# A change to a kernel

A Trainium2 kernel in raw Bass. Each change is traced through the code before it is run; then its result is given, and at the end why.

## The inputs

From the reference program:

~~~python
kernel_name = 'mk_sandwich_d2_jaxref_r8_a6d8a6'
~~~

The reference program's inputs, by name, type and shape:

~~~text
L0_attn_x: float32 [2, 512, 512]
L0_attn_wq: float32 [512, 512]
L0_attn_wk: float32 [512, 512]
L0_attn_wv: float32 [512, 512]
L0_attn_wo: float32 [512, 512]
L0_ffn_gate_w: float32 [1376, 512]
L0_ffn_up_w: float32 [1376, 512]
L0_ffn_down_w: float32 [512, 1376]
L0_ffn_gate_a: float32 [16, 512]
L0_ffn_gate_b: float32 [1376, 16]
L0_ffn_up_a: float32 [16, 512]
L0_ffn_up_b: float32 [1376, 16]
L0_ffn_down_a: float32 [16, 1376]
L0_ffn_down_b: float32 [512, 16]
L1_attn_Win: float32 [64, 512]
L1_attn_bin: float32 [64]
L1_attn_ln1_w: float32 [4, 64]
L1_attn_ln1_b: float32 [4, 64]
L1_attn_phz_re: float32 [4, 64]
L1_attn_phz_im: float32 [4, 64]
L1_attn_lc_re: float32 [4, 64]
L1_attn_lc_im: float32 [4, 64]
L1_attn_sc_lin: float32 [4, 64]
L1_attn_ln2_w: float32 [4, 64]
L1_attn_ln2_b: float32 [4, 64]
L1_attn_W1: float32 [4, 256, 64]
L1_attn_b1: float32 [4, 256]
L1_attn_W2: float32 [4, 64, 256]
L1_attn_b2: float32 [4, 64]
L1_attn_lnl_w: float32 [64]
L1_attn_lnl_b: float32 [64]
L1_attn_Wout: float32 [512, 64]
L1_attn_bout: float32 [512]
L1_ffn_w1: int32 [5504, 64]
L1_ffn_s1: float32 [11008]
L1_ffn_w2: int32 [5504, 64]
L1_ffn_s2: float32 [11008]
L1_ffn_w3: int32 [5504, 64]
L1_ffn_s3: float32 [11008]
~~~

## The kernel

This version passes the check below. Parts that the changes do not touch are left out, as marked.

~~~python
from contextlib import ExitStack
import concourse.bass as bass
from concourse import mybir
F32 = mybir.dt.float32
F32R = mybir.dt.float32r
BF16 = mybir.dt.bfloat16
I32 = mybir.dt.int32
ALU = mybir.AluOpType
ACT = mybir.ActivationFunctionType
AX_X = mybir.AxisListType.X
P = 128
B, S, D = 2, 512, 512
N = B * S
NT = N // P
TB = S // P
KD = D // P
H, HD = 32, 16
NPAIR = H // 2
F = 1376
HT = [(k * P, min(P, F - k * P)) for k in range((F + P - 1) // P)]
GROUPS = [(0, 6), (6, 11)]
RING = 7
RANK = 16
GROUP4 = 64
C = 64
DEPTH, DFF = 4, 256
EPS = 1e-5
TURN_LOW, TURN_HIGH = 32, 16
def sandwich(nc, a, out):
    es = ExitStack()
    sems = {}
    def sem(name):
        if name not in sems:
            sems[name] = es.enter_context(nc.semaphore(name))
        return sems[name]
    def sb(ctx, name, shape, dt=F32):
        return ctx.enter_context(nc.sbuf_tensor(name, shape, dt))
    with es:
        psum = es.enter_context(nc.psum_tensor("psum", [P, 8, 512], F32))
        bank = [psum[:, i, :] for i in range(8)]
        PAIRS = [(b, p) for b in range(B) for p in range(NPAIR)]
# ... lines 42 to 80 left out
        with ExitStack() as sub:
# ... lines 82 to 85 left out
            LORA = [(rows, slice(c * (F + D), (c + 1) * (F + D))) for c, rows in enumerate((112, 48))]
# ... lines 87 to 95 left out
                side_gu = sb(ff, "side_gu", [112, F + D], F32R)
                side_d = sb(ff, "side_d", [107, F + D], F32R)
                wgu_raw = sb(ff, "wgu_raw", [P, 4, KD, P])
                wd_raw = sb(ff, "wd_raw", [P, 2, D])
                wgu_hi = sb(ff, "wgu_hi", [P, 4, KD, P], F32R)
                wgu_lo = sb(ff, "wgu_lo", [P, 4, KD, P], F32R)
                with ExitStack() as rest:
                    wd_hi = sb(rest, "wd_hi", [P, RING, D], F32R)
                    wd_lo = sb(rest, "wd_lo", [P, RING, D], F32R)
                    h_hi = sb(rest, "h_hi", [P, RING, N], F32R)
                    h_lo = sb(rest, "h_lo", [P, RING, N], F32R)
                    sg = sb(rest, "sg", [P, 2, D])
                    hf = sb(rest, "hf", [P, 2, D])
# ... lines 109 to 129 left out
        ONE, TWO, TURN, FLIP, SPREAD, PV, PLACE = range(7)
        NPR = len(PAIRS)
        PERIODS = []
# ... lines 133 to 139 left out
        RINGED = [e for e in PERIODS if e[0] in (ONE, TWO, TURN, FLIP, SPREAD)]
# ... lines 141 to 145 left out
        def pair_of_banks(e):
            return psum[:, 2 * ring[e]:2 * ring[e] + 2, :]
        COMBOS = ((0, 0), (0, 1), (1, 0))
        XT_LAG = 4
        XT = (xt_hi, xt_lo)
        def k_stack(g):
            return w_hi[:, 1 + g % 3 // 2, 2 + g % 3 % 2, :]
        def q_stack(g):
            return (w_hi, w_lo)[g % 2][:, 2, 3, :]
        def q_less_max(g):
            return w_lo[:, 1, 2 + g % 2, :]
        def turn(l):
            return turns[:, l, :, :]
        def hid(m):
            return HT[m][1]
        @block.sync
        def _(sp):
# ... lines 163 to 213 left out
        def _(pool):
            pool_steps = [0]
            def link(ins):
                pool_steps[0] += 1
                ins.then_inc(sem("pool_step"), 1)
                pool.wait_ge(sem("pool_step"), pool_steps[0])
            def inv_std(n, t, stats, done):
                pool.wait_ge(sem(stats), t + 1)
                link(nc.gpsimd.tensor_scalar(ve[:, n, t:t + 1], mv[:, n, t, 1:2], EPS, None, ALU.add))
                nc.gpsimd.tensor_tensor(rstd[:, n, t:t + 1], ve[:, n, t:t + 1], neghalf[:, 0:1], ALU.pow).then_inc(sem(done), 1)
            def gu_low(s, m, g):
                r, n = 2 * (m % 2) + g, hid(m)
                pool.wait_ge(sem(f"whi{s}"), 3 * m + g + 1)
                if m >= 2:
                    pool.wait_ge(sem(f"gu{s}"), 2 * (m - 1))
                nc.gpsimd.tensor_tensor(wgu_lo[:, r, :, 0:n], wgu_raw[:, r, :, 0:n],
                                        wgu_hi[:, r, :, 0:n].bitcast(F32), ALU.subtract).then_inc(sem(f"wlo{s}"), 1)
            def norm_out(s):
                for t in range(NT + 2):
                    if t < NT:
                        inv_std(2 * s + 1, t, f"y_stats{s}", f"y_rstd{s}")
                    if 1 <= t <= NT:
                        u = t - 1
                        pool.wait_ge(sem(f"y_norm{s}"), u + 1)
                        nc.gpsimd.tensor_tensor(x[:, u, :], x[:, u, :], y[:, u, :], ALU.add).then_inc(sem(f"x_sum{s}"), 1)
                    if t >= 2 and s < 3:
                        inv_std(2 * s + 2, t - 2, f"x_stats{s + 1}", f"x_rstd{s + 1}")
                    if s in (0, 2) and t == NT:
                        for g in range(2):
                            gu_low(s + 1, 0, g)
            nc.gpsimd.memset(epst[:, :], EPS).then_inc(sem("eps_set"), 1)
            nc.gpsimd.memset(v[:, :, :], 1.0).then_inc(sem("v_ones"), 1)
            pool.wait_ge(sem("consts_in"), 9 * 16)
            for t in range(NT):
                inv_std(0, t, "x_stats0", "x_rstd0")
            for t in range(NT):
                for j in range(2):
                    u = 2 * t + j
                    pool.wait_ge(sem("rotated"), u + 1)
                    nc.gpsimd.tensor_tensor(qk[:, j, t, :], rot_c[:, j, :], rot_s[:, j, :], ALU.add).then_inc(sem("qk_ready"), 1)
            norm_out(0)
            def ffn(s):
                for v_ in range(len(HT) + 1):
                    if v_ < len(HT):
                        m, n = v_, hid(v_)
                        if m:
                            for g in range(2):
                                gu_low(s, m, g)
                        pool.wait_ge(sem(f"whi{s}"), 3 * m + 3)
                        if m >= RING:
                            pool.wait_ge(sem(f"down{s}"), NT)
                        nc.gpsimd.tensor_tensor(wd_lo[0:n, m % RING, :], wd_raw[0:n, m % 2, :],
                                                wd_hi[0:n, m % RING, :].bitcast(F32), ALU.subtract).then_inc(sem(f"wlo{s}"), 1)
                    if v_ >= 1:
                        m, n = v_ - 1, hid(v_ - 1)
                        for hf_ in range(2):
                            u = 2 * m + hf_
                            pool.wait_ge(sem(f"h_hi{s}"), u + 1)
                            if m >= RING:
                                pool.wait_ge(sem(f"down{s}"), NT)
                            nc.gpsimd.tensor_tensor(h_lo[0:n, m % RING, hf_ * 512:hf_ * 512 + 512], hf[0:n, u % 2, :],
                                                    h_hi[0:n, m % RING, hf_ * 512:hf_ * 512 + 512].bitcast(F32),
                                                    ALU.subtract).then_inc(sem(f"h_lo{s}"), 1)
                    if s == 1 and v_ == 1:
                        pool.wait_ge(sem("p_sq"), 1)
                        nc.gpsimd.tensor_tensor(pw[:, 1, :], pw[:, 0, :], neghalf[:, 0:4], ALU.pow).then_inc(sem("p_inv"), 1)
            ffn(1)
            norm_out(1)
            for l in range(DEPTH):
                pool.wait_ge(sem("mix_silu"), l + 1)
                nc.gpsimd.tensor_tensor(wk[:, 4, :], wk[:, 2, :], turn(l)[:, 1, :], ALU.mult).then_inc(sem("sin_mod"), 1)
                pool.wait_ge(sem("sin_scan"), l + 1)
                nc.gpsimd.tensor_tensor(wk[:, 8, :], wk[:, 6, :], turn(l)[:, 1, :], ALU.mult).then_inc(sem("sin_demod"), 1)
                if l == 0:
                    pool.wait_ge(sem("side_in3"), 32)
                    nc.gpsimd.tensor_copy(scale_hi[:, :], scale_gu[:, 0:F]).then_inc(sem("side_hi3"), 1)
                    nc.gpsimd.tensor_copy(side_gu[0:48, F:F + D], scale_gu[:, F:F + D]).then_inc(sem("side_hi3"), 1)
                elif l == 1:
                    nc.gpsimd.tensor_copy(side_d[:, 0:F + D // 2], scale_d[:, :]).then_inc(sem("side_hi3"), 1)
            norm_out(2)
            ffn(3)
            norm_out(3)
        @block.scalar
        def _(act):
            def xt_tile(s, t):
                if 0 <= t < NT:
                    act.wait_ge(sem(f"xt_psum{s}"), t + 1)
                    nc.scalar.activation(xt_hi[:, :, t * P:(t + 1) * P], bank[6 + t % 2][:, :].rearrange("p (k n) -> p k n", k=KD),
                                         ACT.Copy).then_inc(sem(f"xt_hi{s}"), 1)
# ... lines 303 to 339 left out
            def w_high(s, m):
                n = hid(m)
                for g in range(2):
                    r = 2 * (m % 2) + g
                    act.wait_ge(sem(f"wfull{s}"), 3 * m + g + 1)
                    if m >= 2:
                        act.wait_ge(sem(f"gu{s}"), 2 * (m - 1))
                    nc.scalar.activation(wgu_hi[:, r, :, 0:n], wgu_raw[:, r, :, 0:n], ACT.Copy).then_inc(sem(f"whi{s}"), 1)
            for t in range(NT + XT_LAG + 1):
# ... lines 349 to 354 left out
                if t < NT:
# ... lines 356 to 358 left out
                    nc.scalar.activation(o_hi[:, t % 2, :, :], bank[4 + t % 2][:, :].rearrange("p (k n) -> p k n", k=KD),
                                         ACT.Copy).then_inc(sem("o_hi"), 1)
                if 1 <= t <= NT:
                    act.wait_ge(sem("wo_done"), t)
                    nc.scalar.activation(y[:, t - 1, :], bank[(t - 1) % 2][:, :], ACT.Copy).then_inc(sem("y_ready0"), 1)
                xt_tile(1, t - 1 - XT_LAG)
            def ffn(s):
                def wd_high(m):
                    n = hid(m)
                    act.wait_ge(sem(f"wfull{s}"), 3 * m + 3)
                    if m >= RING:
                        act.wait_ge(sem(f"down{s}"), NT)
                    nc.scalar.activation(wd_hi[0:n, m % RING, :], wd_raw[0:n, m % 2, :], ACT.Copy).then_inc(sem(f"whi{s}"), 1)
                def hidden(m):
                    n = hid(m)
                    for hf_ in range(2):
                        u = 2 * m + hf_
                        act.wait_ge(sem(f"gu{s}"), u + 1)
                        if u >= 2:
                            act.wait_ge(sem(f"h_full{s}"), u - 1)
                        nc.scalar.activation(sg[0:n, u % 2, :], bank[2 * (u % 2)][0:n, :], ACT.Silu).then_inc(sem(f"silu{s}"), 1)
                        act.wait_ge(sem(f"h_full{s}"), u + 1)
                        if m >= RING:
                            act.wait_ge(sem(f"down{s}"), NT)
                        nc.scalar.activation(h_hi[0:n, m % RING, hf_ * 512:hf_ * 512 + 512], hf[0:n, u % 2, :],
                                             ACT.Copy).then_inc(sem(f"h_hi{s}"), 1)
                def partial():
                    for t in range(NT):
                        act.wait_ge(sem(f"down{s}"), t + 1)
                        nc.scalar.activation(y[:, t, :], bank[4 + t % 2][:, :], ACT.Copy).then_inc(sem(f"y_part{s}"), 1)
                wd_high(0)
                for m in range(len(HT)):
                    if m + 1 < len(HT):
                        w_high(s, m + 1)
                        if m != GROUPS[0][1]:
                            wd_high(m + 1)
                    hidden(m)
                    if m == GROUPS[0][1]:
                        partial()
                        wd_high(m + 1)
            ffn(1)
            for t in range(NT):
                xt_tile(2, t)
            act.wait_ge(sem("mixer_in"), 144)
            nc.scalar.activation(win_hi[:, :, :], win_raw[:, :, :], ACT.Copy).then_inc(sem("win_hi"), 1)
            act.wait_ge(sem("p_abs"), 1)
            nc.scalar.activation(pw[:, 3, :], pw[:, 2, :], ACT.Tanh).then_inc(sem("decay"), 1)
            act.wait_ge(sem("eps_set"), 1)
            def mix_norm(n):
                act.wait_ge(sem("centred"), n + 1)
                nc.scalar.activation(wk[:, 0, :], bank[0][:, :], ACT.Square).then_inc(sem("mix_sq"), 1)
                act.wait_ge(sem("mix_var"), n + 1)
                nc.scalar.activation(wk[:, 1, :], bank[1][:, :], ACT.Ln, bias=epst[:, 0:1]).then_inc(sem("mix_ln"), 1)
                act.wait_ge(sem("mix_ln"), n + 1)
                nc.scalar.activation(wk[:, 9, :], wk[:, 1, :], ACT.Exp, scale=-0.5).then_inc(sem("mix_rstd"), 1)
# ... lines 414 to 431 left out
        def _(dve):
            dve_steps = [0]
            def link(ins):
                dve_steps[0] += 1
                ins.then_inc(sem("dve_step"), 1)
                dve.wait_ge(sem("dve_step"), dve_steps[0])
            def stats(n, t, src, done):
                link(nc.vector.bn_stats(bnst[:, :], src))
                nc.vector.bn_aggr(mv[:, n, t, :], bnst[:, :]).then_inc(sem(done), 1)
                dve.wait_ge(sem(done), t + 1)
            def norm_x(s, t):
                dve.wait_ge(sem(f"x_rstd{s}"), t + 1)
                if t >= 2:
                    dve.wait_ge(sem(f"xt_psum{s}"), t - 1)
                nc.vector.tensor_scalar(xn[:, t % 2, :], x[:, t, :], mv[:, 2 * s, t, 0:1], rstd[:, 2 * s, t:t + 1],
                                        ALU.subtract, ALU.mult).then_inc(sem(f"xn{s}"), 1)
            def low_xt(s, t):
                dve.wait_ge(sem(f"xt_hi{s}"), t + 1)
                nc.vector.tensor_tensor(xt_lo[:, :, t * P:(t + 1) * P], bank[6 + t % 2][:, :].rearrange("p (k n) -> p k n", k=KD),
                                        xt_hi[:, :, t * P:(t + 1) * P].bitcast(F32), ALU.subtract).then_inc(sem(f"xt_ready{s}"), 1)
            def full(s, m, c):
                n, q = hid(m), 3 * m + c
                dve.wait_ge(sem(f"wraw{s}_{m % 2}"), 48 * (m // 2 + 1))
                if c < 2:
                    r = 2 * (m % 2) + c
                    w, ps = wgu_raw[:, r, :, 0:n], bank[6 + q % 2][:, :].rearrange("p (k n) -> p k n", k=KD)[:, :, 0:n]
                else:
                    w, ps = wd_raw[0:n, m % 2, :], bank[6 + q % 2][0:n, :]
                if s == 1:
                    dve.wait_ge(sem(f"prep{s}"), q + 1)
                    nc.vector.tensor_tensor(w, w, ps, ALU.add).then_inc(sem(f"wfull{s}"), 1)
                    return
                wi = w.bitcast(I32)
                if c < 2:
                    link(nc.vector.tensor_scalar(wi, wi, shifts[:, 4, 0:1], shifts[:, 4, 1:2],
                                                 ALU.logical_shift_left, ALU.arith_shift_right))
                else:
                    for e in range(4):
                        part = wi.rearrange("p (d e) -> p d e", e=4)[:, :, e]
                        ins = nc.vector.tensor_scalar(part, part, shifts[0:n, e, 0:1], shifts[0:n, e, 1:2],
                                                      ALU.logical_shift_left, ALU.arith_shift_right)
                    link(ins)
                dve.wait_ge(sem(f"prep{s}"), q + 1)
                if c < 2:
                    nc.vector.tensor_tensor(w, wi, ps, ALU.mult).then_inc(sem(f"wfull{s}"), 1)
                else:
                    nc.vector.tensor_tensor(w.rearrange("p (e two) -> p two e", two=2), wi.rearrange("p (e two) -> p two e", two=2),
                                            ps.rearrange("p (two e) -> p two e", two=2), ALU.mult).then_inc(sem(f"wfull{s}"), 1)
            def norm_out(s, make_y=None):
                for t in range(NT + XT_LAG):
                    if s == 0 and t in (2, 3):
                        n, cols = LORA[t - 2]
                        raw, hi, dst = lora[0:n, cols], lora_hi[0:n, cols], (side_gu, side_d)[t - 2]
                        dve.wait_ge(sem("side_hi1"), t - 1)
                        for c, cols in enumerate((slice(0, F), slice(F, F + D))):
                            nc.vector.scalar_tensor_tensor(out=dst[0:n, cols], in0=hi[:, cols].bitcast(F32), scalar=low_rows[0:n, c:c + 1],
                                                           in1=raw[:, cols], op0=ALU.mult, op1=ALU.add).then_inc(sem("side_ready1"), 1)
                    if s in (0, 2) and t == XT_LAG:
                        for c in range(3):
                            full(s + 1, 0, c)
                    if t < NT:
                        if make_y:
                            make_y(t)
                        dve.wait_ge(sem(f"y_ready{s}"), t + 1)
                        stats(2 * s + 1, t, y[:, t, :], f"y_stats{s}")
                    if 1 <= t <= NT:
                        dve.wait_ge(sem(f"y_rstd{s}"), t)
                        nc.vector.tensor_scalar(y[:, t - 1, :], y[:, t - 1, :], mv[:, 2 * s + 1, t - 1, 0:1],
                                                rstd[:, 2 * s + 1, t - 1:t], ALU.subtract, ALU.mult).then_inc(sem(f"y_norm{s}"), 1)
                    if s < 3:
                        if 2 <= t <= NT + 1:
                            dve.wait_ge(sem(f"x_sum{s}"), t - 1)
                            stats(2 * s + 2, t - 2, x[:, t - 2, :], f"x_stats{s + 1}")
                        if 3 <= t <= NT + 2:
                            norm_x(s + 1, t - 3)
                        if t >= 4:
                            low_xt(s + 1, t - 4)
# ... lines 509 to 516 left out
            def w_low(j, dst):
                dve.wait_ge(sem("w_split_hi"), j + 1)
                nc.vector.tensor_tensor(w_lo[:, dst, :, :], w_raw[:, :, :], w_hi[:, dst, :, :].bitcast(F32),
                                        ALU.subtract).then_inc(sem("w_split"), 1)
# ... lines 521 to 544 left out
            for e in PERIODS:
# ... lines 546 to 560 left out
                elif what == FLIP:
# ... lines 562 to 565 left out
                    nc.vector.tensor_tensor(y[:, TB * b:TB * b + TB, 4 * HD * n:4 * HD * (n + 1)].rearrange("p i (h d) -> p i h d", h=4),
                                            src[:, :, :, 0:HD], einv[:, g, :, :].unsqueeze(3).to_broadcast([P, TB, 4, HD]),
                                            ALU.mult).then_inc(sem("o_ready"), 1)
                elif what == SPREAD:
                    dve.wait_ge(sem("stack_psum"), g + 1)
                    nc.vector.tensor_copy(q_stack(g), pair_of_banks(e)[:, 0, :]).then_inc(sem("q_stack"), 1)
                elif what == PLACE:
                    dve.wait_ge(sem("placed"), g + 1)
                    nc.vector.tensor_tensor(q_less_max(g), bank[6][:, :], q_stack(g).bitcast(F32), ALU.add).then_inc(sem("q_less_max"), 1)
            def turned_low(t):
                dve.wait_ge(sem("o_hi"), t + 1)
                nc.vector.tensor_tensor(o_lo[:, t % 2, :, :], bank[4 + t % 2][:, :].rearrange("p (k n) -> p k n", k=KD),
                                        o_hi[:, t % 2, :, :].bitcast(F32), ALU.subtract).then_inc(sem("o_split"), 1)
            norm_out(0, turned_low)
            PR, PI, LR, LI = 2, 3, 4, 5
            def complex_mul(dst, ac, as_, bc, bs, t1, t2):
                nc.vector.tensor_tensor(t1, ac, bc, ALU.mult)
                link(nc.vector.tensor_tensor(t2, as_, bs, ALU.mult))
                link(nc.vector.tensor_tensor(dst[0], t1, t2, ALU.subtract))
                nc.vector.tensor_tensor(t1, ac, bs, ALU.mult)
                link(nc.vector.tensor_tensor(t2, as_, bc, ALU.mult))
                link(nc.vector.tensor_tensor(dst[1], t1, t2, ALU.add))
            def phasor_square():
                dve.wait_ge(sem("chan_in"), 16)
                nc.vector.tensor_tensor(pw[:, 4, :], chan[:, PR, :], chan[:, PR, :], ALU.mult)
                link(nc.vector.tensor_tensor(pw[:, 5, :], chan[:, PI, :], chan[:, PI, :], ALU.mult))
                link(nc.vector.tensor_tensor(pw[:, 5, :], pw[:, 4, :], pw[:, 5, :], ALU.add))
                link(nc.vector.tensor_scalar(pw[:, 7, :], pw[:, 5, :], 0.0, None, ALU.is_equal))
                nc.vector.tensor_tensor(pw[:, 0, :], pw[:, 5, :], pw[:, 7, :], ALU.add).then_inc(sem("p_sq"), 1)
            def double(table, n):
                last_c, last_s = (table[:, c, :, n - 1:n].to_broadcast([P, DEPTH, n]) for c in range(2))
                complex_mul([table[:, c, :, n:2 * n] for c in range(2)], table[:, 0, :, 0:n], table[:, 1, :, 0:n], last_c, last_s,
                            turn_tmp[:, 0, :, 0:n], turn_tmp[:, 1, :, 0:n])
            def low_powers():
                dve.wait_ge(sem("p_inv"), 1)
                nc.vector.tensor_tensor(pw[:, 2, :], pw[:, 5, :], pw[:, 1, :], ALU.mult).then_inc(sem("p_abs"), 1)
                nc.vector.tensor_tensor(low_turn[:, 1, :, 0], chan[:, PI, :], pw[:, 1, :], ALU.mult)
                link(nc.vector.tensor_tensor(low_turn[:, 0, :, 0], chan[:, PR, :], pw[:, 1, :], ALU.mult))
                link(nc.vector.tensor_tensor(low_turn[:, 0, :, 0], low_turn[:, 0, :, 0], pw[:, 7, :], ALU.add))
                n = 1
                while n < TURN_LOW:
                    double(low_turn, n)
                    n *= 2
            def high_powers():
                nc.vector.memset(high_turn[:, 0, :, 0:1], 1.0)
                nc.vector.memset(high_turn[:, 1, :, 0:1], 0.0)
                link(nc.vector.tensor_copy(high_turn[:, :, :, 1], low_turn[:, :, :, TURN_LOW - 1]))
                n = 1
                while n < TURN_HIGH:
                    double(high_turn[:, :, :, 1:TURN_HIGH + 1], n)
                    n *= 2
            def full_turn(l, t1, t2):
                grid = [P, TURN_HIGH, TURN_LOW]
                def square(ap):
                    return ap.rearrange("p (i j) -> p i j", j=TURN_LOW)
                low = [low_turn[:, c, l, :].unsqueeze(1).to_broadcast(grid) for c in range(2)]
                high = [high_turn[:, c, l, 0:TURN_HIGH].unsqueeze(2).to_broadcast(grid) for c in range(2)]
                complex_mul([square(turn(l)[:, c, :]) for c in range(2)], low[0], low[1], high[0], high[1], square(t1), square(t2))
            def ffn(s):
                def hidden(m):
                    n = hid(m)
                    for hf_ in range(2):
                        u = 2 * m + hf_
                        dve.wait_ge(sem(f"silu{s}"), u + 1)
                        if u >= 2:
                            dve.wait_ge(sem(f"h_lo{s}"), u - 1)
                        nc.vector.tensor_tensor(hf[0:n, u % 2, :], sg[0:n, u % 2, :], bank[2 * (u % 2) + 1][0:n, :],
                                                ALU.mult).then_inc(sem(f"h_full{s}"), 1)
                for m in range(len(HT)):
                    if m + 1 < len(HT):
                        for c in range(3):
                            full(s, m + 1, c)
                    hidden(m)
                    if s == 1:
                        if m == 0:
                            phasor_square()
                        elif m == 1:
                            low_powers()
                        elif m == 2:
                            high_powers()
                def make_y(t):
                    dve.wait_ge(sem(f"down{s}"), NT + t + 1)
                    dve.wait_ge(sem(f"y_part{s}"), t + 1)
                    nc.vector.tensor_tensor(y[:, t, :], y[:, t, :], bank[4 + t % 2][:, :], ALU.add).then_inc(sem(f"y_ready{s}"), 1)
                norm_out(s, make_y)
            ffn(1)
            dve.wait_ge(sem("mixer_in"), 144)
            dve.wait_ge(sem("win_hi"), 1)
            nc.vector.tensor_tensor(win_lo[:, :, :], win_raw[:, :, :], win_hi[:, :, :].bitcast(F32), ALU.subtract).then_inc(sem("win_split"), 1)
            link(nc.vector.tensor_scalar(pw[:, 6, :], chan[:, LI, :], -1.0, None, ALU.mult))
            full_turn(0, wk[:, 0, :], wk[:, 1, :])
# ... lines 657 to 662 left out
            def mix_norm(n):
                dve.wait_ge(sem("mix_rstd"), n + 1)
                nc.vector.tensor_tensor(wk[:, 7, :], bank[0][:, :], wk[:, 9, :], ALU.mult).then_inc(sem("mix_norm"), 1)
# ... lines 666 to 698 left out
            def mixer_y(t):
                dve.wait_ge(sem("mix_out"), t + 1)
                nc.vector.tensor_tensor(y[:, t, :], bank[2 + t % 2][:, :], bout[:, :], ALU.add).then_inc(sem("y_ready2"), 1)
# ... lines 702 to 704 left out
        def _(pe):
            def xt_tile(s, t):
                if 0 <= t < NT:
                    pe.wait_ge(sem(f"xn{s}"), t + 1)
                    if t >= 2:
                        pe.wait_ge(sem(f"xt_ready{s}"), t - 1)
                    elif s in (1, 3):
                        pe.wait_ge(sem(f"wfull{s}"), 3)
                    for k in range(KD):
                        ins = nc.tensor.transpose(bank[6 + t % 2][:, k * P:(k + 1) * P], xn[:, t % 2, k * P:(k + 1) * P], ident[:, :])
                    ins.then_inc(sem(f"xt_psum{s}"), 1)
            def split_product(dst, lhs, rhs, ks, start=True, stop=True):
                todo = [(k, i, j) for k in ks for i, j in COMBOS]
                for n, (k, i, j) in enumerate(todo):
                    ins = nc.tensor.matmul(dst, lhs(i, k), rhs(j, k), start=start and n == 0, stop=stop and n == len(todo) - 1)
                return ins
# ... lines 721 to 724 left out
            W = (w_hi, w_lo)
# ... lines 726 to 739 left out
            def ring_free(e):
                n = RINGED.index(e)
                if n >= 3:
                    before = RINGED[n - 3]
                    for reader in {ONE: ("row_max",), TWO: ("exp",), TURN: ("block_split",), FLIP: ("o_ready",),
                                   SPREAD: ("k_stack", "q_stack")}[before[0]]:
                        pe.wait_ge(sem(reader), nth[before] + 1)
            def masked(dst, lhs, rhs, diagonal, mask, unit):
                for h in range(2):
                    rows = slice(64 * h, 64 * h + 64)
                    nc.tensor.matmul(dst[:, h, :], lhs[rows, :], rhs[rows, :], start=True, stop=False)
                for h in range(2):
                    ins = nc.tensor.matmul(dst[:, h, diagonal:diagonal + P], mask, unit, start=False, stop=True)
                return ins
# ... lines 754 to 806 left out
                                               probs[:, (TB * g + i) % 3, h, 0:(TB - i) * P], start=(i == 0), stop=(i == TB - 1))
                    ins.then_inc(sem("pv"), 1)
            pe.wait_ge(sem("o_ready"), NPR // 2)
            def prep(s, m):
                h0, n = HT[m]
                height, up_row = (3 * RANK, 64) if s == 1 else (16, 32)
                for c in range(3):
                    q = 3 * m + c
                    if q == 0:
                        pe.wait_ge(sem(f"side_ready{s}"), 4 if s == 1 else 2)
                    elif q == 3:
                        pe.wait_ge(sem(f"xt_ready{s}"), NT)
                    if q >= 2:
                        pe.wait_ge(sem(f"wfull{s}"), q - 1)
                    dst = bank[6 + q % 2]
                    if c < 2:
                        rows = slice(up_row * c, up_row * c + height)
                        for k in range(KD):
                            ins = nc.tensor.matmul(dst[:, k * P:k * P + n], side_gu[rows, F + k * P:F + k * P + P], side_gu[rows, h0:h0 + n],
                                                   start=True, stop=True)
                    elif s == 1:
                        ins = nc.tensor.matmul(dst[0:n, :], side_d[0:height, h0:h0 + n], side_d[0:height, F:F + D], start=True, stop=True)
                    else:
                        for e in range(2):
                            if e:
                                ins.then_inc(sem("scales_even"), 1)
                                pe.wait_ge(sem("scales_even"), m + 1)
                            rows = slice(64 * e, 64 * e + 43)
                            for part in range(2):
                                cols = slice(F + D // 2 * part, F + D // 2 * (part + 1))
                                ins = nc.tensor.matmul(dst[0:n, e * 256:e * 256 + 256], side_d[rows, h0:h0 + n], side_d[rows, cols],
                                                       start=(part == 0), stop=(part == 1))
                    ins.then_inc(sem(f"prep{s}"), 1)
            for t in range(NT + XT_LAG + 1):
                if t < NT:
                    if t >= 2:
# ... lines 843 to 846 left out
                if 1 <= t <= NT:
# ... lines 848 to 851 left out
                    split_product(bank[c % 2][:, :], lambda i, k: (o_hi, o_lo)[i][:, c % 2, k, :],
                                  lambda i, k: W[i][:, 0, k, :], range(KD)).then_inc(sem("wo_done"), 1)
                if t == XT_LAG:
                    prep(1, 0)
                xt_tile(1, t - 1 - XT_LAG)
            def ffn(s):
                def gate_up(m):
                    n = hid(m)
                    for hf_ in range(2):
                        u = 2 * m + hf_
                        pe.wait_ge(sem(f"wlo{s}"), 3 * m + 2)
                        if u >= 2:
                            pe.wait_ge(sem(f"h_full{s}"), u - 1)
                        for g in range(2):
                            ins = split_product(bank[2 * (u % 2) + g][0:n, :],
                                                lambda i, k: (wgu_hi, wgu_lo)[i][:, 2 * (m % 2) + g, k, 0:n],
                                                lambda i, k: XT[i][:, k, hf_ * 512:hf_ * 512 + 512], range(KD))
                        ins.then_inc(sem(f"gu{s}"), 1)
                def down(gq):
                    m0, m1 = GROUPS[gq]
                    pe.wait_ge(sem(f"h_lo{s}"), 2 * m1)
                    pe.wait_ge(sem(f"wlo{s}"), 3 * m1)
                    for t in range(NT):
                        if t >= 2:
                            pe.wait_ge(sem(f"y_ready{s}" if gq else f"y_part{s}"), t - 1)
                        elif gq:
                            pe.wait_ge(sem(f"y_part{s}"), NT)
                        todo = [(m, i, j) for m in range(m0, m1) for i, j in COMBOS]
                        for c, (m, i, j) in enumerate(todo):
                            n = hid(m)
                            ins = nc.tensor.matmul(bank[4 + t % 2][:, :], (h_hi, h_lo)[i][0:n, m % RING, t * P:(t + 1) * P],
                                                   (wd_hi, wd_lo)[j][0:n, m % RING, :], start=(c == 0), stop=(c == len(todo) - 1))
                        ins.then_inc(sem(f"down{s}"), 1)
                        if gq and s < 3:
                            xt_tile(s + 1, t - XT_LAG)
                for m in range(len(HT)):
                    if m + 1 < len(HT):
                        prep(s, m + 1)
                    gate_up(m)
                    if m == GROUPS[0][1]:
                        down(0)
                down(1)
            ffn(1)
# ... lines 895 to 898 left out
            for b in range(B):
                split_product(bank[b][:, :], lambda i, k: (win_hi, win_lo)[i][:, k, :],
                              lambda i, k: XT[i][:, k, b * S:(b + 1) * S], range(KD)).then_inc(sem("mix_in"), 1)
            def mix_norm(n):
                pe.wait_ge(sem("h_ready"), n + 1)
                nc.tensor.matmul(bank[0][:, :], cmat[:, :], hm[:, :], start=True, stop=True).then_inc(sem("centred"), 1)
                pe.wait_ge(sem("mix_sq"), n + 1)
                nc.tensor.matmul(bank[1][:, :], bmat[:, :], wk[:, 0, :], start=True, stop=True).then_inc(sem("mix_var"), 1)
            for l in range(DEPTH):
                mix_norm(2 * l)
                mix_norm(2 * l + 1)
                pe.wait_ge(sem("mix_affine"), l + 1)
                for f in range(2):
                    for b in range(B):
                        rows = slice(C * b, C * b + C)
                        nc.tensor.matmul(bank[2 + 2 * f + b][:, :], w1t[rows, l, f * P:(f + 1) * P], wk[rows, 8, :],
                                         start=True, stop=True).then_inc(sem("mix_up"), 1)
                pe.wait_ge(sem("mix_act"), 4 * l + 4)
                for b in range(B):
# ... lines 918 to 923 left out
            for t in range(NT + XT_LAG):
                if t < NT:
# ... lines 926 to 928 left out
                    nc.tensor.matmul(bank[2 + t % 2][:, :], wk[rows, 8, (t % TB) * P:(t % TB + 1) * P], wout[rows, :],
                                     start=True, stop=True).then_inc(sem("mix_out"), 1)
                if t == XT_LAG - 1:
                    prep(3, 0)
                xt_tile(3, t - XT_LAG)
            ffn(3)
def kernel(**inputs):
# ... lines 936 to 940 left out
    A = {k: np.asarray(w) for k, w in inputs.items()}
# ... lines 942 to 969 left out
    def factors(name):
        return np.tile(np.concatenate([A[f"L0_ffn_{name}_b"].T, A[f"L0_ffn_{name}_a"]], 1), (3, 1))
    arr["side_gu1"] = np.concatenate([factors("gate"), np.zeros((64 - 3 * RANK, F + D), f32), factors("up")], 0)
    arr["side_d1"] = np.tile(np.concatenate([A["L0_ffn_down_a"], A["L0_ffn_down_b"].T], 1), (3, 1))
# ... lines 974 to 978 left out
    def byte_of(w, rows, cols):
        return np.concatenate([w, w], axis=1).reshape(rows, cols).T
# ... lines 981 to 988 left out
        for part in range(2):
# ... lines 990 to 1021 left out
    for name, w in arr.items():
        w = np.ascontiguousarray(w)
        arrays["in_" + name] = w
        aps[name] = nc.dram_tensor("in_" + name, w.shape, _mybir.dt.from_np(w.dtype), kind="ExternalInput").ap()
    out = nc.dram_tensor("out", (N, D), F32, kind="ExternalOutput").ap()
# ... lines 1027 to 1030 left out
~~~

## The check

Each version is built for the chip and then run in the instruction-level simulator with its race detector on. The run must end, and the outputs must be finite and agree with the reference within bounds. A version can fail by a data race, a semaphore race, a deadlock, NaN or inf, wrong values, a read of memory that it has not written, or a refusal by the build. The simulator fills memory that was never written with NaN and refuses most reads of bytes that still belong to an earlier tile.

## Change 1, to the kernel above

~~~diff
--- before.py
+++ after.py
@@ -156,6 +156,11 @@
             return w_lo[:, 1, 2 + g % 2, :]
         def turn(l):
             return turns[:, l, :, :]
+        PREPS, done = [], 3
+        for u in range(2 * len(HT)):
+            upto = min(done + 2, 3 * (u // 2 + 3), 3 * len(HT))
+            PREPS.append(range(done, upto))
+            done = upto
         def hid(m):
             return HT[m][1]
         @block.sync
@@ -253,30 +258,35 @@
                     nc.gpsimd.tensor_tensor(qk[:, j, t, :], rot_c[:, j, :], rot_s[:, j, :], ALU.add).then_inc(sem("qk_ready"), 1)
             norm_out(0)
             def ffn(s):
-                for v_ in range(len(HT) + 1):
-                    if v_ < len(HT):
-                        m, n = v_, hid(v_)
-                        if m:
-                            for g in range(2):
-                                gu_low(s, m, g)
-                        pool.wait_ge(sem(f"whi{s}"), 3 * m + 3)
-                        if m >= RING:
-                            pool.wait_ge(sem(f"down{s}"), NT)
-                        nc.gpsimd.tensor_tensor(wd_lo[0:n, m % RING, :], wd_raw[0:n, m % 2, :],
-                                                wd_hi[0:n, m % RING, :].bitcast(F32), ALU.subtract).then_inc(sem(f"wlo{s}"), 1)
-                    if v_ >= 1:
-                        m, n = v_ - 1, hid(v_ - 1)
-                        for hf_ in range(2):
-                            u = 2 * m + hf_
-                            pool.wait_ge(sem(f"h_hi{s}"), u + 1)
-                            if m >= RING:
-                                pool.wait_ge(sem(f"down{s}"), NT)
-                            nc.gpsimd.tensor_tensor(h_lo[0:n, m % RING, hf_ * 512:hf_ * 512 + 512], hf[0:n, u % 2, :],
-                                                    h_hi[0:n, m % RING, hf_ * 512:hf_ * 512 + 512].bitcast(F32),
-                                                    ALU.subtract).then_inc(sem(f"h_lo{s}"), 1)
-                    if s == 1 and v_ == 1:
+                def wd_low(m):
+                    n = hid(m)
+                    pool.wait_ge(sem(f"whi{s}"), 3 * m + 3)
+                    if m >= RING:
+                        pool.wait_ge(sem(f"down{s}"), NT)
+                    nc.gpsimd.tensor_tensor(wd_lo[0:n, m % RING, :], wd_raw[0:n, m % 2, :],
+                                            wd_hi[0:n, m % RING, :].bitcast(F32), ALU.subtract).then_inc(sem(f"wlo{s}"), 1)
+                def h_low(u):
+                    m, n, cols = u // 2, hid(u // 2), slice(u % 2 * 512, u % 2 * 512 + 512)
+                    pool.wait_ge(sem(f"h_hi{s}"), u + 1)
+                    if m >= RING:
+                        pool.wait_ge(sem(f"down{s}"), NT)
+                    nc.gpsimd.tensor_tensor(h_lo[0:n, m % RING, cols], hf[0:n, u % 2, :], h_hi[0:n, m % RING, cols].bitcast(F32),
+                                            ALU.subtract).then_inc(sem(f"h_lo{s}"), 1)
+                wd_low(0)
+                for m in range(len(HT)):
+                    if m < 2:
+                        h_low(2 * m)
+                    if m + 1 < len(HT):
+                        for g in range(2):
+                            gu_low(s, m + 1, g)
+                    if m >= 2:
+                        h_low(2 * m)
+                    h_low(2 * m + 1)
+                    if s == 1 and m == 3:
                         pool.wait_ge(sem("p_sq"), 1)
                         nc.gpsimd.tensor_tensor(pw[:, 1, :], pw[:, 0, :], neghalf[:, 0:4], ALU.pow).then_inc(sem("p_inv"), 1)
+                    if m + 1 < len(HT):
+                        wd_low(m + 1)
             ffn(1)
             norm_out(1)
             for l in range(DEPTH):
@@ -369,32 +379,32 @@
                     if m >= RING:
                         act.wait_ge(sem(f"down{s}"), NT)
                     nc.scalar.activation(wd_hi[0:n, m % RING, :], wd_raw[0:n, m % 2, :], ACT.Copy).then_inc(sem(f"whi{s}"), 1)
-                def hidden(m):
-                    n = hid(m)
-                    for hf_ in range(2):
-                        u = 2 * m + hf_
-                        act.wait_ge(sem(f"gu{s}"), u + 1)
-                        if u >= 2:
-                            act.wait_ge(sem(f"h_full{s}"), u - 1)
-                        nc.scalar.activation(sg[0:n, u % 2, :], bank[2 * (u % 2)][0:n, :], ACT.Silu).then_inc(sem(f"silu{s}"), 1)
-                        act.wait_ge(sem(f"h_full{s}"), u + 1)
-                        if m >= RING:
-                            act.wait_ge(sem(f"down{s}"), NT)
-                        nc.scalar.activation(h_hi[0:n, m % RING, hf_ * 512:hf_ * 512 + 512], hf[0:n, u % 2, :],
-                                             ACT.Copy).then_inc(sem(f"h_hi{s}"), 1)
+                def hidden(u):
+                    m, n, cols = u // 2, hid(u // 2), slice(u % 2 * 512, u % 2 * 512 + 512)
+                    act.wait_ge(sem(f"gu{s}"), u + 1)
+                    if u >= 2:
+                        act.wait_ge(sem(f"h_full{s}"), u - 1)
+                    nc.scalar.activation(sg[0:n, u % 2, :], bank[2 * (u % 2)][0:n, :], ACT.Silu).then_inc(sem(f"silu{s}"), 1)
+                    act.wait_ge(sem(f"h_full{s}"), u + 1)
+                    if m >= RING:
+                        act.wait_ge(sem(f"down{s}"), NT)
+                    nc.scalar.activation(h_hi[0:n, m % RING, cols], hf[0:n, u % 2, :], ACT.Copy).then_inc(sem(f"h_hi{s}"), 1)
                 def partial():
                     for t in range(NT):
                         act.wait_ge(sem(f"down{s}"), t + 1)
                         nc.scalar.activation(y[:, t, :], bank[4 + t % 2][:, :], ACT.Copy).then_inc(sem(f"y_part{s}"), 1)
                 wd_high(0)
                 for m in range(len(HT)):
+                    if m < 2:
+                        hidden(2 * m)
                     if m + 1 < len(HT):
                         w_high(s, m + 1)
-                        if m != GROUPS[0][1]:
-                            wd_high(m + 1)
-                    hidden(m)
+                    if m >= 2:
+                        hidden(2 * m)
+                    hidden(2 * m + 1)
                     if m == GROUPS[0][1]:
                         partial()
+                    if m + 1 < len(HT):
                         wd_high(m + 1)
             ffn(1)
             for t in range(NT):
@@ -489,6 +499,9 @@
                     if s in (0, 2) and t == XT_LAG:
                         for c in range(3):
                             full(s + 1, 0, c)
+                    if s == 0:
+                        for u in (0, 1) if t == 0 else (t + 1,) if t + 1 < NT else ():
+                            turned_low(u)
                     if t < NT:
                         if make_y:
                             make_y(t)
@@ -576,7 +589,7 @@
                 dve.wait_ge(sem("o_hi"), t + 1)
                 nc.vector.tensor_tensor(o_lo[:, t % 2, :, :], bank[4 + t % 2][:, :].rearrange("p (k n) -> p k n", k=KD),
                                         o_hi[:, t % 2, :, :].bitcast(F32), ALU.subtract).then_inc(sem("o_split"), 1)
-            norm_out(0, turned_low)
+            norm_out(0)
             PR, PI, LR, LI = 2, 3, 4, 5
             def complex_mul(dst, ac, as_, bc, bs, t1, t2):
                 nc.vector.tensor_tensor(t1, ac, bc, ALU.mult)
@@ -622,26 +635,21 @@
                 high = [high_turn[:, c, l, 0:TURN_HIGH].unsqueeze(2).to_broadcast(grid) for c in range(2)]
                 complex_mul([square(turn(l)[:, c, :]) for c in range(2)], low[0], low[1], high[0], high[1], square(t1), square(t2))
             def ffn(s):
-                def hidden(m):
-                    n = hid(m)
-                    for hf_ in range(2):
-                        u = 2 * m + hf_
-                        dve.wait_ge(sem(f"silu{s}"), u + 1)
-                        if u >= 2:
-                            dve.wait_ge(sem(f"h_lo{s}"), u - 1)
-                        nc.vector.tensor_tensor(hf[0:n, u % 2, :], sg[0:n, u % 2, :], bank[2 * (u % 2) + 1][0:n, :],
-                                                ALU.mult).then_inc(sem(f"h_full{s}"), 1)
-                for m in range(len(HT)):
-                    if m + 1 < len(HT):
-                        for c in range(3):
-                            full(s, m + 1, c)
-                    hidden(m)
+                for u in range(2 * len(HT)):
+                    n = hid(u // 2)
+                    dve.wait_ge(sem(f"silu{s}"), u + 1)
+                    if u >= 2:
+                        dve.wait_ge(sem(f"h_lo{s}"), u - 1)
+                    nc.vector.tensor_tensor(hf[0:n, u % 2, :], sg[0:n, u % 2, :], bank[2 * (u % 2) + 1][0:n, :],
+                                            ALU.mult).then_inc(sem(f"h_full{s}"), 1)
+                    for q in PREPS[u]:
+                        full(s, q // 3, q % 3)
                     if s == 1:
-                        if m == 0:
+                        if u == 7:
                             phasor_square()
-                        elif m == 1:
+                        elif u == 9:
                             low_powers()
-                        elif m == 2:
+                        elif u == 11:
                             high_powers()
                 def make_y(t):
                     dve.wait_ge(sem(f"down{s}"), NT + t + 1)
@@ -807,36 +815,35 @@
                                                probs[:, (TB * g + i) % 3, h, 0:(TB - i) * P], start=(i == 0), stop=(i == TB - 1))
                     ins.then_inc(sem("pv"), 1)
             pe.wait_ge(sem("o_ready"), NPR // 2)
-            def prep(s, m):
+            def prep(s, q):
+                m, c = divmod(q, 3)
                 h0, n = HT[m]
                 height, up_row = (3 * RANK, 64) if s == 1 else (16, 32)
-                for c in range(3):
-                    q = 3 * m + c
-                    if q == 0:
-                        pe.wait_ge(sem(f"side_ready{s}"), 4 if s == 1 else 2)
-                    elif q == 3:
-                        pe.wait_ge(sem(f"xt_ready{s}"), NT)
-                    if q >= 2:
-                        pe.wait_ge(sem(f"wfull{s}"), q - 1)
-                    dst = bank[6 + q % 2]
-                    if c < 2:
-                        rows = slice(up_row * c, up_row * c + height)
-                        for k in range(KD):
-                            ins = nc.tensor.matmul(dst[:, k * P:k * P + n], side_gu[rows, F + k * P:F + k * P + P], side_gu[rows, h0:h0 + n],
-                                                   start=True, stop=True)
-                    elif s == 1:
-                        ins = nc.tensor.matmul(dst[0:n, :], side_d[0:height, h0:h0 + n], side_d[0:height, F:F + D], start=True, stop=True)
-                    else:
-                        for e in range(2):
-                            if e:
-                                ins.then_inc(sem("scales_even"), 1)
-                                pe.wait_ge(sem("scales_even"), m + 1)
-                            rows = slice(64 * e, 64 * e + 43)
-                            for part in range(2):
-                                cols = slice(F + D // 2 * part, F + D // 2 * (part + 1))
-                                ins = nc.tensor.matmul(dst[0:n, e * 256:e * 256 + 256], side_d[rows, h0:h0 + n], side_d[rows, cols],
-                                                       start=(part == 0), stop=(part == 1))
-                    ins.then_inc(sem(f"prep{s}"), 1)
+                if q == 0:
+                    pe.wait_ge(sem(f"side_ready{s}"), 4 if s == 1 else 2)
+                elif q == 3:
+                    pe.wait_ge(sem(f"xt_ready{s}"), NT)
+                if q >= 2:
+                    pe.wait_ge(sem(f"wfull{s}"), q - 1)
+                dst = bank[6 + q % 2]
+                if c < 2:
+                    rows = slice(up_row * c, up_row * c + height)
+                    for k in range(KD):
+                        ins = nc.tensor.matmul(dst[:, k * P:k * P + n], side_gu[rows, F + k * P:F + k * P + P], side_gu[rows, h0:h0 + n],
+                                               start=True, stop=True)
+                elif s == 1:
+                    ins = nc.tensor.matmul(dst[0:n, :], side_d[0:height, h0:h0 + n], side_d[0:height, F:F + D], start=True, stop=True)
+                else:
+                    for e in range(2):
+                        if e:
+                            ins.then_inc(sem("scales_even"), 1)
+                            pe.wait_ge(sem("scales_even"), m + 1)
+                        rows = slice(64 * e, 64 * e + 43)
+                        for part in range(2):
+                            cols = slice(F + D // 2 * part, F + D // 2 * (part + 1))
+                            ins = nc.tensor.matmul(dst[0:n, e * 256:e * 256 + 256], side_d[rows, h0:h0 + n], side_d[rows, cols],
+                                                   start=(part == 0), stop=(part == 1))
+                ins.then_inc(sem(f"prep{s}"), 1)
             for t in range(NT + XT_LAG + 1):
                 if t < NT:
                     if t >= 2:
@@ -852,25 +859,24 @@
                     split_product(bank[c % 2][:, :], lambda i, k: (o_hi, o_lo)[i][:, c % 2, k, :],
                                   lambda i, k: W[i][:, 0, k, :], range(KD)).then_inc(sem("wo_done"), 1)
                 if t == XT_LAG:
-                    prep(1, 0)
+                    for q in range(3):
+                        prep(1, q)
                 xt_tile(1, t - 1 - XT_LAG)
             def ffn(s):
-                def gate_up(m):
-                    n = hid(m)
-                    for hf_ in range(2):
-                        u = 2 * m + hf_
-                        pe.wait_ge(sem(f"wlo{s}"), 3 * m + 2)
-                        if u >= 2:
-                            pe.wait_ge(sem(f"h_full{s}"), u - 1)
-                        for g in range(2):
-                            ins = split_product(bank[2 * (u % 2) + g][0:n, :],
-                                                lambda i, k: (wgu_hi, wgu_lo)[i][:, 2 * (m % 2) + g, k, 0:n],
-                                                lambda i, k: XT[i][:, k, hf_ * 512:hf_ * 512 + 512], range(KD))
-                        ins.then_inc(sem(f"gu{s}"), 1)
+                def gate_up(u):
+                    m, n = u // 2, hid(u // 2)
+                    if u == 0:
+                        pe.wait_ge(sem(f"xt_ready{s}"), NT)
+                    pe.wait_ge(sem(f"wlo{s}"), 3 * m + 2)
+                    if u >= 2:
+                        pe.wait_ge(sem(f"h_full{s}"), u - 1)
+                    for g in range(2):
+                        ins = split_product(bank[2 * (u % 2) + g][0:n, :],
+                                            lambda i, k: (wgu_hi, wgu_lo)[i][:, 2 * (m % 2) + g, k, 0:n],
+                                            lambda i, k: XT[i][:, k, u % 2 * 512:u % 2 * 512 + 512], range(KD))
+                    ins.then_inc(sem(f"gu{s}"), 1)
                 def down(gq):
                     m0, m1 = GROUPS[gq]
-                    pe.wait_ge(sem(f"h_lo{s}"), 2 * m1)
-                    pe.wait_ge(sem(f"wlo{s}"), 3 * m1)
                     for t in range(NT):
                         if t >= 2:
                             pe.wait_ge(sem(f"y_ready{s}" if gq else f"y_part{s}"), t - 1)
@@ -879,16 +885,19 @@
                         todo = [(m, i, j) for m in range(m0, m1) for i, j in COMBOS]
                         for c, (m, i, j) in enumerate(todo):
                             n = hid(m)
+                            if t == 0 and (i, j) == COMBOS[0]:
+                                pe.wait_ge(sem(f"h_lo{s}"), 2 * m + 2)
+                                pe.wait_ge(sem(f"wlo{s}"), 3 * m + 3)
                             ins = nc.tensor.matmul(bank[4 + t % 2][:, :], (h_hi, h_lo)[i][0:n, m % RING, t * P:(t + 1) * P],
                                                    (wd_hi, wd_lo)[j][0:n, m % RING, :], start=(c == 0), stop=(c == len(todo) - 1))
                         ins.then_inc(sem(f"down{s}"), 1)
                         if gq and s < 3:
                             xt_tile(s + 1, t - XT_LAG)
-                for m in range(len(HT)):
-                    if m + 1 < len(HT):
-                        prep(s, m + 1)
-                    gate_up(m)
-                    if m == GROUPS[0][1]:
+                for u in range(2 * len(HT)):
+                    gate_up(u)
+                    for q in PREPS[u]:
+                        prep(s, q)
+                    if u == 2 * GROUPS[0][1] + 1:
                         down(0)
                 down(1)
             ffn(1)
@@ -929,7 +938,8 @@
                     nc.tensor.matmul(bank[2 + t % 2][:, :], wk[rows, 8, (t % TB) * P:(t % TB + 1) * P], wout[rows, :],
                                      start=True, stop=True).then_inc(sem("mix_out"), 1)
                 if t == XT_LAG - 1:
-                    prep(3, 0)
+                    for q in range(3):
+                        prep(3, q)
                 xt_tile(3, t - XT_LAG)
             ffn(3)
 def kernel(**inputs):
~~~

### Trace

1. The hunks in order.
 - Module level: `PREPS`, one range of preparation numbers q for each u in 0..21.
 - Pool `ffn`: split into `wd_low(m)` and `h_low(u)`; touches `wlo`, `h_lo`, `whi`, `h_hi`, `down`. The `p_sq` wait moves to m == 3.
 - Scalar `ffn`: `hidden(u)`, `w_high` and `wd_high` reordered around `partial()`.
 - DVE `norm_out(0)`: `turned_low` runs one tile ahead; touches `o_lo`, banks 4 and 5, `o_split`.
 - DVE `ffn`: the `hf` product comes first, then `full` for `PREPS[u]`; the phasor work moves to u = 7, 9, 11.
 - PE: `prep(s, q)`, `gate_up(u)` and waits inside `down`; banks 0-7.

2. `PREPS` by hand, with `upto = min(done + 2, 3 * (u // 2 + 3), 33)`. u0: 3,4. u1: 5,6. u2: 7,8. u3: 9,10. u4: 11,12. u5: 13,14. u6: 15,16. u7: 17 (cap 18). u8: 18,19. u9: 20. u10: 21,22. u11: 23. u12: 24,25. u13: 26. u14: 27,28. u15: 29. u16: 30,31. u17: 32. u18 to u21: empty. Each q from 3 to 32 appears once, in order, and PE and DVE share the list. `prep` and `wfull` therefore count as before.

3. Counter order. Scalar `whi`: `wd_high(0)` gives 3, `w_high(1)` 5, `wd_high(1)` 6, `w_high(2)` 8. Pool `wlo`: `wd_low(0)` 3, `gu_low` of m = 1 gives 5, `wd_low(1)` 6. The thresholds 3m+g+1, 3m+2 and 3m+3 keep their meaning. `h_lo` counts in u order.

4. Can the start lock up? PE issues `gate_up(0)`, which needs `wlo` 2 from `norm_out` and `xt_ready` 8, both issued earlier. Scalar then runs silu 0, DVE `h_full` 1, scalar `h_hi` 1, Pool `h_low(0)`. DVE goes on to `full` 3 and 4 after `prep` 3 and 4. `w_high(1)` needs `wfull` 4 and 5, which is what u = 0 gives. `hidden(1)` follows, then `wd_high(1)` needs `wfull` 6 from u = 1. `w_high(2)`, placed before `hidden(3)`, needs `wfull` 8: q = 7 is at u = 2. No cycle.

5. Steady part: `w_high(m+1)` stands before `hidden(2m)`, so q = 3m+4 must be at u ≤ 2m-1. m=2: q 10 at u 3. m=3: q 13 at u 5. m=4: q 16 at u 6. m=5: q 19 at u 8. m=6: q 22 at u 10. m=9: q 31 at u 16. All hold. Its wait on `gu` for 2m needs `gate_up(2m-1)`, already issued before PE's u = 2m.

6. Raw slots: `full` for weight tile m' starts as early as u = 2m'-4 (m' = 4: q 12 at u 4), earlier than before. The load can need only readers of tile m'-2 for reuse, ending with `wlo` 3m'-3. That is `wd_low(m'-2)`, at the end of Pool iteration m'-3, after `h_low(2m'-5)`. That product is issued before DVE reaches u = 2m'-4. m' = 5 needs 12, given after `h_low(5)`; DVE asks at u = 6. m' = 6 needs 15, behind the `p_sq` wait; DVE gives `p_sq` at u = 7 and asks at u = 8. The conditions in `ffn_loads` are left out, so this rests on the printed readers.

7. The phasor wait: Pool stops after `h_low(7)` for `p_sq`. DVE before `phasor_square` needs `full(17)`, tile 5, loaded after `wlo` 12. Pool's `p_inv` meets `low_powers` at u = 9. `high_powers` at u = 11 reads `low_turn` after the closing link of `complex_mul`. Closed.

8. Ring and `down(0)`. PE after u = 13 runs `down(0)` for m 0..5. Group 0 needs `h_lo` 12 and `wlo` 18, waited per m on t = 0, before the first product of that m; combos are inner, so the low parts are covered too. Scalar reaches `partial()` after `hidden(13)`. That needs DVE u = 13, which follows `full(24)` and `full(25)`. Their preparations are issued by PE at u = 12, and tile 8's load needs `wlo` 21 from `wd_low(6)`, which has no ring wait. Then `wd_high(7)` waits `down` 8, which `partial` has already met. `w_high(8)` needs `wfull` 26 (q 25, u 12). `gate_up(14)` needs `wlo` 23, given before `h_low(12)`. `full(27)` at u = 14 needs `wlo` 24, `wd_low(7)`: whi 24 comes before silu 15. Closed. `down(1)` waits up to `h_lo` 22 and `wlo` 33 after every `prep` and `gate_up` is issued.

9. Banks. `prep(q)` overwrites bank 6+q%2 after `wfull` q-1, hence after the read of q-2. `gate_up(u)` waits `h_full` u-1, which follows both readers of its bank pair. The first `gate_up` used to be covered by the wait in `prep` q = 3; the new `if u == 0: pe.wait_ge(sem(f"xt_ready{s}"), NT)` replaces it, covering `xt_hi`, `xt_lo` and the earlier readers of banks 0-3. `xt_tile(2, 0)` in bank 6 waits `xn2`, which DVE issues after `full(32)` has been read by later waits on that chain (`wfull` 33 feeds `wlo` 33, then `down`).

10. Overwrites of `wgu_hi`/`wgu_lo`: `gu` ≥ 2(m-1) covers `gate_up(2m-3)`, the last reader of tile m-2. `sg` is held by `h_full` u-1, `hf` by `h_lo` u-1, which itself follows `h_hi`.

11. `turned_low` ahead: does `o_lo` slot 0 get overwritten while output product 0 reads it? DVE at t = 1 runs `turned_low(2)`; at t = 0 it waited `y_ready0` ≥ 1, incremented by a copy after `act.wait_ge(sem("wo_done"), t)` with t = 1. In general, `turned_low(u)` follows `y_ready0` ≥ u-1, so product u-2 is complete. Last trip t = 6 gives 7; t = 7 gives none; eight in all. The name is bound before `norm_out(0)` is called.

12. Lock there: `turned_low(t+1)` needs `o_hi` t+2, issued by scalar iteration t+1 before its y copy. The left-out scalar lines 349-354 could hold a wait for `wfull1`. In the old order DVE reached `full(1,0,*)` only after `y_ready0` 4, from scalar iteration 4, so a passing kernel cannot wait for `wfull1` before iteration 5. The new order needs only `o_hi` 5, also iteration 4, before `full`; and `turned_low(5)` stands after `full`. PE at t = 4 issues product 3 before `prep`, needing `o_split` 4, given at DVE t = 2. Closed.

13. Operands and sizes are unchanged; no tensor is added. `prep` calls are all converted to q form in printed lines, `prep(3, q)` included.

14. No fault is found. The riskiest new access is `gate_up(0)` reading `xt_lo` before any `prep` of q = 3, closed by the new `xt_ready` wait; next is the early `full(12)`, whose load gate is unseen. The forecast is a pass.

Verdict before the run: it passes the check (chance of passing: 88 in 100).

### Result

The version passed the check.

## Why change 1 passed

A near version deadlocked:

~~~text
DeadlockException: Deadlock detected!
simulate(): machine quiescent with 28 timeline(s) still parked — deadlock:
  core 0 I-1436: parked on SemWait { wait: SyncWait { sync_type: semaphore, id: 186, ant_name: Some("o_psum"), wait_mode: sem_ge_imm, wait_value: Some(6), wait_reg: None }, receive_overhead_ns: 4 }
  core 0 I-2857: parked on SemWait { wait: SyncWait { sync_type: semaphore, id: 187, ant_name: Some("o_hi"), wait_mode: sem_ge_imm, wait_value: Some(6), wait_reg: None }, receive_overhead_ns: 7 }
[cut]
~~~

From that version to this one:

~~~diff
--- before.py
+++ after.py
@@ -490,7 +490,4 @@
             def norm_out(s, make_y=None):
                 for t in range(NT + XT_LAG):
-                    if s == 0:
-                        for u in (0, 1) if t == 0 else (t + 1,) if t + 1 < NT else ():
-                            turned_low(u)
                     if s == 0 and t in (2, 3):
                         n, cols = LORA[t - 2]
@@ -503,4 +500,7 @@
                         for c in range(3):
                             full(s + 1, 0, c)
+                    if s == 0:
+                        for u in (0, 1) if t == 0 else (t + 1,) if t + 1 < NT else ():
+                            turned_low(u)
                     if t < NT:
                         if make_y:
~~~

The place most easily broken is trip `t == XT_LAG` (4) of the DVE's `norm_out(0)`. In the passing version `full(1, 0, c)` runs before `turned_low(5)`. On that trip the PE calls `prep(1, q)` for q 0 to 2. At q = 2 `pe.wait_ge(sem(f"wfull{s}"), q - 1)` needs `wfull1` 1, which only `full(1, 0, 0)` gives. Before `full` the DVE needs `o_hi` only up to 5 (`turned_low(4)` at t = 3), which comes from trip 4, before the `prep` calls.

The near version puts the `turned_low` block above `full`. At t = 4 the DVE then waits for `o_hi` 6 first. That needs `o_psum` 6 from trip 5 on the PE, which stands behind the `prep(1, 2)` wait for `wfull1` 1. The cycle is DVE, scalar, PE, DVE. The message shows two of its links: I-1436 parked on `o_psum` 6, likely the scalar engine, and I-2857 on `o_hi` 6, likely the DVE. The PE's wait is in the part cut off. The lines that increment `o_psum` are left out, but the value 6 fits one per trip.

The deciding rule comes from the code: each engine passes its own waits in program order. The kernel before the change ran `turned_low(t)` after `full`, through `make_y`, so it asked only for `o_hi` 5 there.

On a chip. No chip run of this version is shown, and a pass in the simulator leaves that open.

The trace in hindsight. The forecast was right. Step 12 decided it: it records that "`turned_low(5)` stands after `full`" and that only `o_hi` 5 is needed before `full`, both true on recount. It looked for the danger in the left-out scalar lines 349-354 and did not name the printed wait that closes the cycle, `wfull1` 1 at q = 2 in `prep`. Step 1 is false in "Module level: `PREPS`": the list is built inside `sandwich`. The pass settles, for the simulator, the load gate in `ffn_loads`, on which step 6 rested, and the scalar lines doubted in step 12. The `PREPS` ranges and semaphore counts in steps 2 to 11 recount correctly.

To carry over. When a consumer is moved one tile ahead in a loop that also serves a one-off block, check on that block's trip whether the new wait needs a producer trip that lies behind a wait for the block itself.
